# A change to a kernel

A Trainium2 kernel in raw Bass. Each change is traced through the code before it is run; then its result is given, and at the end why.

## The inputs

From the reference program:

~~~python
kernel_name = 'mk_xattn_seq_d4_seqx_r4_b56f73'
~~~

The reference program's inputs, by name, type and shape:

~~~text
x: float32 [4, 512, 512]
ctx_2048: float32 [4, 1601, 512]
mask_BxS2_bf1: bool [4, 1601]
mask_Bx1xSxS2_ff0: float32 [4, 1, 512, 1601]
mask_BxS2_ik0: int32 [4, 1601]
L0_xattn_ln1_w: float32 [512]
L0_xattn_ln1_b: float32 [512]
L0_xattn_ln2_w: float32 [512]
L0_xattn_ln2_b: float32 [512]
L0_xattn_maa_x: float32 [512]
L0_xattn_maa_w1: float32 [512, 160]
L0_xattn_maa_w2: float32 [5, 32, 512]
L0_xattn_maa_stack: float32 [5, 512]
L0_xattn_time_decay: float32 [512]
L0_xattn_decay_w1: float32 [512, 64]
L0_xattn_decay_w2: float32 [64, 512]
L0_xattn_faaaa: float32 [32, 16]
L0_xattn_Wr: float32 [512, 512]
L0_xattn_Wk: float32 [512, 512]
L0_xattn_Wv: float32 [512, 512]
L0_xattn_Wg: float32 [512, 512]
L0_xattn_Wo: float32 [512, 512]
L0_xattn_gn_w: float32 [512]
L0_xattn_gn_b: float32 [512]
L0_xattn_ffn_maa_k: float32 [512]
L0_xattn_ffn_maa_r: float32 [512]
L0_xattn_ffn_Wk: float32 [512, 512]
L0_xattn_ffn_Wr: float32 [512, 512]
L0_xattn_ffn_Wv: float32 [512, 512]
L1_xattn_Wq: float32 [512, 512]
L1_xattn_Wk: float32 [512, 512]
L1_xattn_Wv: float32 [512, 512]
L1_xattn_Wo: float32 [512, 512]
L1_xattn_ln_gamma: float32 [512]
L1_xattn_ln_beta: float32 [512]
L1_xattn_gate: float32 [1]
L2_xattn_Wq: float32 [512, 512]
L2_xattn_bq: float32 [512]
L2_xattn_Wk: float32 [512, 128]
L2_xattn_bk: float32 [128]
L2_xattn_Wv: float32 [512, 128]
L2_xattn_bv: float32 [128]
L2_xattn_Wo: float32 [512, 512]
L2_xattn_bo: float32 [512]
L2_xattn_gamma: float32 [512]
L2_xattn_beta: float32 [512]
L3_xattn_q_w: float32 [512, 512]
L3_xattn_q_b: float32 [512]
L3_xattn_kv_w: float32 [512, 1024]
L3_xattn_kv_b: float32 [1024]
L3_xattn_out_w: float32 [512, 512]
L3_xattn_out_b: float32 [512]
L3_xattn_postnorm_w: float32 [512]
L3_xattn_mlp_w1: float32 [512, 2048]
L3_xattn_mlp_b1: float32 [2048]
L3_xattn_mlp_w2: float32 [2048, 512]
L3_xattn_mlp_b2: float32 [512]
~~~

## The kernel

This version passes the check below. Parts that the changes do not touch are left out, as marked.

~~~python
from contextlib import ExitStack
import concourse.bass as bass
from concourse import mybir
F32, F16 = mybir.dt.float32, mybir.dt.float16
U8, I32 = mybir.dt.uint8, mybir.dt.int32
ALU, ACT, AX = mybir.AluOpType, mybir.ActivationFunctionType, mybir.AxisListType
P = 128
B, T, E = 4, 512, 512
C = E // P
S2 = 1601
KT = 512
FULL, TAIL = S2 // KT, S2 % KT
HS = 16
MASKED = 32768.0
QUAD = 4
class Phase:
    def __init__(self, nc, ctx, tag):
        self.nc, self.ctx, self.tag, self.sems = nc, ctx, tag, []
    def sb(self, name, shape, dt=F32):
        return self.ctx.enter_context(self.nc.sbuf_tensor(f"{self.tag}_{name}", shape, dt))
    def ps(self, name, shape, dt=F32):
        return self.ctx.enter_context(self.nc.psum_tensor(f"{self.tag}_{name}", shape, dt))
# ... lines 23 to 34 left out
class Chain:
    def __init__(self, eng, sem):
        self.eng, self.sem, self.n = eng, sem, 0
    def __call__(self, ins):
        ins.then_inc(self.sem, 1)
# ... lines 40 to 51 stand in the diff
        ins.then_inc(self.product, 1)
        self.j += 1
class Drains:
    def __init__(self, nc, act, psum, product, drained):
        self.nc, self.act, self.psum, self.product, self.drained, self.j = nc, act, psum, product, drained, 0
    def __call__(self, out, func, m=P, n=T, **kw):
        self.act.wait_ge(self.product, self.j + 1)
        self.nc.scalar.activation(out, self.psum[0:m, self.j % 8, 0:n], func, **kw).then_inc(self.drained, 1)
        self.j += 1
def bc(ap, n):
    return ap.unsqueeze(1).broadcast_to([ap.shape[0], n, ap.shape[1]])
# ... lines 63 to 71 left out
    ph = Phase(nc, ctx, "const")
# ... lines 73 to 81 left out
def rwkv_inputs(nc, w, k):
    with ExitStack() as ctx:
        ph = Phase(nc, ctx, "mix")
        W = {n: Halves(ph.sb(n + "h", [P, C, E], F16), ph.sb(n + "l", [P, C, E], F16)) for n in ("Wk", "Wv", "Wr", "Wg")}
        w1 = ph.sb("w1", [P, C, 160])
# ... lines 87 to 114 left out
        psum = ph.ps("psum", [P, 8, T])
        small, product, drained, step = ph.sem("small"), ph.sem("product"), ph.sem("drained"), ph.sem("step")
        vrounded, vsplit, vstored = ph.sem("vrounded"), ph.sem("vsplit"), ph.sem("vstored")
        wloaded = {n: ph.sem(f"{n}_loaded") for n in ("w1", "w2", "dw", "Wk", "Wv", "Wr", "Wg")}
# ... lines 119 to 157 left out
        ends, total = {}, 0
        for b, what, part in order():
# ... lines 160 to 163 left out
        with nc.Block() as block:
            @block.sync
            def _(sp):
# ... lines 167 to 188 left out
                load_weight("w1", w1[:], chunked(w["maa_w1"]))
# ... lines 190 to 227 left out
            def _(pe):
                group = Banks(nc, pe, psum, product, drained)
                def mix_two(i, j):
                    for c in range(C):
# ... lines 232 to 234 left out
                        for n in (i, j):
                            r = slice(32 * n, 32 * n + 32)
                            nc.tensor.matmul(psum[:, group.j % 8, :], w2[r, f], th[r, :], start=True, stop=True,
# ... lines 238 to 240 left out
                def square_means():
                    if group.j >= 8:
                        pe.wait_ge(drained, group.j - 7)
                    for j in range(T // P):
                        ins = nc.tensor.matmul(psum[:, group.j % 8, j:j + 1], sq[:, 0, j * P:(j + 1) * P], k["mean"][:, 0:1],
# ... lines 246 to 248 left out
                def spread_rows():
                    if group.j >= 8:
                        pe.wait_ge(drained, group.j - 7)
                    for j in range(T // P):
                        ins = nc.tensor.matmul(psum[:, group.j % 8, j * P:(j + 1) * P], rowinv[:, j:j + 1].broadcast_to([P, P]),
# ... lines 254 to 256 left out
                for b, what, part in order():
# ... lines 258 to 266 left out
                    elif what == "lora":
                        if b == 0:
                            pe.wait_ge(wloaded["w1"], 16)
                        pe.wait_ge(shifted, b + 1)
                        group([(w1[:, c, 0:P], u[:, c, :]) for c in range(C)])
                        group([(w1[:, c, P:160], u[:, c, :]) for c in range(C)], m=32)
# ... lines 273 to 294 left out
                    else:
# ... lines 296 to 302 left out
                        for o in part:
                            group(split_pairs([(W[weight][:, c, o * P:(o + 1) * P], half[i][:, c, :]) for c in range(C)]))
            @block.scalar
            def _(act):
                drain = Drains(nc, act, psum, product, drained)
# ... lines 308 to 410 left out
            def _(dve):
# ... lines 412 to 440 left out
                def centre(b):
                    dve.wait_ge(drained, ends[b, "mean"])
                    nc.vector.tensor_tensor(x[b % 2][:], x[b % 2][:], bc(mean[:], C), ALU.subtract).then_inc(centred, 1)
# ... lines 444 to 517 left out
def norm_products(k, pe, group, x, squares, squared, n=T):
# ... lines 519 to 526 left out
def norm_steps(nc, dve, link, x, mean, centred_x, std, gamma, beta, out, drained, centred, mean_at, std_at, done, n=T):
    dve.wait_ge(drained, mean_at)
    nc.vector.tensor_tensor(centred_x[:, :, 0:n], x[:, :, 0:n], bc(mean[:, 0:n], C), ALU.subtract).then_inc(centred, 1)
# ... lines 530 to 536 left out
def split_store(sp, sem, w, name, b, rows, hi, lo, cols=slice(0, T)):
    n = cols.stop - cols.start if isinstance(cols, slice) else T
    for part, half in (("hi", hi), ("lo", lo)):
        dst = w[name + part].rearrange("(b c p) t -> b p c t", b=B, p=P)[b]
        sp.dma_start(dst[:, :, cols], half[:, :, 0:n]).then_inc(sem, 16)
def rwkv_outputs(nc, w, k):
    with ExitStack() as ctx:
        ph = Phase(nc, ctx, "ffn")
        WEIGHTS = ("Wo0", "ffn_Wk", "ffn_Wv", "ffn_Wr", "Wq1")
        split = lambda n, shape: Halves(ph.sb(n + "h", shape, F16), ph.sb(n + "l", shape, F16))
        W = {n: split(n, [P, C, E]) for n in WEIGHTS}
# ... lines 548 to 557 left out
        psum = ph.ps("psum", [P, 8, T])
        small, rows, product, drained, step = (ph.sem(n) for n in ("small", "rows", "product", "drained", "step"))
# ... lines 560 to 611 left out
        ends, count = {}, 0
        for b, what, part in order():
# ... lines 614 to 617 left out
        with nc.Block() as block:
# ... lines 619 to 667 left out
            def _(pe):
                group = Banks(nc, pe, psum, product, drained)
# ... lines 670 to 743 left out
            def _(act):
                drain = Drains(nc, act, psum, product, drained)
# ... lines 746 to 933 left out
            def _(dve):
# ... lines 935 to 968 left out
                def centre(b):
                    dve.wait_ge(drained, ends[b, "mean"])
                    nc.vector.tensor_tensor(o[:], x[b % 2][:], bc(mean[:], C), ALU.subtract).then_inc(centred, 1)
# ... lines 972 to 979 left out
                def scale_rows(b):
                    dve.wait_ge(drained, ends[b, "spread"])
                    nc.vector.tensor_tensor(o[:], o[:], bc(std[:], C), ALU.mult).then_inc(scaled, 1)
# ... lines 983 to 1071 left out
WSCALE = 32.0
class Halves:
    def __init__(self, hi, lo):
        self.hi, self.lo = hi, lo
    def __getitem__(self, at):
        return Halves(self.hi[at], self.lo[at])
def split_pairs(pairs):
    return [p for l, r in pairs for p in ((l.hi, r.hi), (l.hi, r.lo), (l.lo, r.hi))]
class Stretch:
    def __init__(self, t):
        self.t, self.b, self.i = t, t // TILES, t % TILES
        self.t0 = self.i * KT
        self.n = min(KT, S2 - self.t0)
        self.width = [min(P, self.n - P * m) for m in range(-(-self.n // P))]
        full = self.n == KT
        self.first = PRELUDE + self.b * LOOP + self.i * LONG
        self.steps = LONG if full else LOOP - LONG * (TILES - 1)
# ... lines 1089 to 1116 left out
def scan_and_keys(nc, w, k):
    with ExitStack() as ctx:
        ph = Phase(nc, ctx, "scan")
        STEPS, AFTER = B * C * HS, 8
        SR, ZR, VR, CR, PB = 4, 8, 4, 3, 5
# ... lines 1122 to 1124 left out
        ends, when, cost, count = {}, {}, {}, 0
# ... lines 1126 to 1150 left out
        W = {n: Halves(ph.sb(n + "h", [P, C, m], F16), ph.sb(n + "l", [P, C, m], F16))
# ... lines 1152 to 1156 left out
        hi, lo = ([ph.sb(f"{n}{i}", [P, C, KT], F16) for i in range(2)] for n in ("hi", "lo"))
# ... lines 1158 to 1169 left out
        psum = ph.ps("psum", [P, CR, KT])
        first, ready, pickready = ph.sem("first"), ph.sem("ready"), ph.sem("pickready")
# ... lines 1172 to 1175 left out
        product, drained, copied = ph.sem("product"), ph.sem("drained"), ph.sem("copied")
# ... lines 1177 to 1191 left out
        with nc.Block() as block:
            @block.sync
            def _(sp):
# ... lines 1195 to 1252 left out
                for part in range(2):
                    of = w["c_sel"].rearrange("(h d) s p -> d h s p", d=HS)[0:8, :, 0:8, :]
                    sp.dma_start(picked[64 * part:64 * part + 64], of).then_inc(first, 16)
                sp.dma_start(s0[:], w["state"].rearrange("b (c p) d -> p (b c) d", p=P)).then_inc(first, 16)
                sp.dma_start(bonus[:], column(w["faaaa"])).then_inc(first, 16)
                for n in vec:
                    sp.dma_start(vec[n][:], w[n]).then_inc(first, 16)
                for n in row:
                    sp.dma_start(row[n][:], w[n].unsqueeze(0)).then_inc(first, 16)
# ... lines 1262 to 1284 left out
            def _(pe):
# ... lines 1286 to 1355 left out
                pe.wait_ge(first, 16 * 9)
# ... lines 1357 to 1664 left out
def attention(nc, w, k, layer, add=False):
# ... lines 1666 to 1673 left out
    WITH_ONES = layer == 2
    BANKS = 1 if WITH_ONES else 2
    RING1, RING2 = (4, 3) if WITH_ONES else (3, 3)
# ... lines 1677 to 1682 left out
    NB = 3
    OUTS = QUAD if dh < 32 else 1
    NP = 2 if WITH_ONES else 3
    PH = QUAD - 1
    PADDS, DADDS = PH * (NT - 1), NT - 1
    with ExitStack() as ctx:
        ph = Phase(nc, ctx, f"att{layer}{'m' if add else ''}")
# ... lines 1690 to 1695 left out
        part = ph.sb("part", [P, QUAD * C, PIECES])
# ... lines 1697 to 1700 left out
        scores1 = ph.ps("scores1", [P, RING1, T])
# ... lines 1702 to 1713 left out
        shifted, masked, exped, mixdone, evacuated, normed, stored, step = (
            ph.sem(n) for n in ("shifted", "masked", "exped", "mixdone", "evacuated", "normed", "stored", "step"))
# ... lines 1716 to 1759 left out
        def run(j, steps, left=None):
            left = left if left is not None else steps + 2
# ... lines 1762 to 1767 left out
            with nc.Block() as block:
# ... lines 1769 to 1806 left out
                def _(pe):
                    seen1 = 0
                    for s, (p2, p1, _) in enumerate(plan):
                        def pass1():
# ... lines 1811 to 1813 left out
                            for u in range(UNITS + 1):
                                n = seen1 * (UNITS + 1) + u
                                if n >= RING1:
                                    pe.wait_ge(reduced, n - RING1 + 1)
# ... lines 1818 to 1829 left out
                        if p2:
# ... lines 1831 to 1834 left out
                            def shift(kt, h):
                                n = (s * NT + kt) * QUAD + h
                                kw = min(P, NK - kt * P)
                                if n >= RING2:
                                    pe.wait_ge(masked if add else exped, n - RING2 + 1)
# ... lines 1840 to 1842 left out
                            def mix(t):
                                kw = min(P, NK - t * P)
                                pe.wait_ge(exped, (s * NT + t + 1) * QUAD)
# ... lines 1846 to 1885 left out
                def _(act):
                    for s, (p2, p1, _) in enumerate(plan):
                        def top_row():
# ... lines 1889 to 1892 left out
                            nc.scalar.activation(topT[:], scores1[0:QUAD * C, slot, 0:P], ACT.Identity).then_inc(rounded, 1)
                        for kt in range(NT if p2 else 0):
# ... lines 1895 to 1902 left out
                            for h in range(QUAD):
# ... lines 1904 to 1906 left out
                                nc.scalar.activation(prob[g % NP][0:kw, h, :], src[0:kw, n % RING2, :], ACT.Exp).then_inc(exped, 1)
# ... lines 1908 to 1912 left out
                def _(pool):
                    for g in range(0 if BANKS == 1 else steps * NT):
# ... lines 1915 to 1920 left out
                        for h in range(PH):
                            n = s * PADDS + (kt - 1) * PH + h
                            pool.wait_ge(exped, g * QUAD + h + 1)
# ... lines 1924 to 1929 left out
                def _(dve):
# ... lines 1931 to 1945 left out
                    def add_up(s, kt):
                        g, kw, h = s * NT + kt, min(P, NK - kt * P), QUAD - 1
                        dve.wait_ge(exped, (g + 1) * QUAD)
# ... lines 1949 to 1956 left out
                    for s, (p2, p1, _) in enumerate(plan):
                        def pass1():
                            for u in range(UNITS):
# ... lines 1960 to 1964 left out
                                if add:
                                    if n >= RING1:
                                        dve.wait_ge(reduced, n - RING1 + 1)
# ... lines 1968 to 1985 left out
                        if p2 and add:
# ... lines 1987 to 1989 left out
                            for kt in range(NT):
# ... lines 1991 to 1993 left out
                                for h in range(QUAD):
                                    n = (s * NT + kt) * QUAD + h
                                    dve.wait_ge(shifted, n + 1)
                                    if n >= RING2:
                                        dve.wait_ge(exped, n - RING2 + 1)
# ... lines 1999 to 2040 left out
def cross_attention(nc, w, k, layer):
# ... lines 2042 to 2045 left out
    N = B * C
    G = N * NT
# ... lines 2048 to 2053 left out
    RING1, RING2, NB, NP = 3, 3, 4, 5
# ... lines 2055 to 2075 left out
    with ExitStack() as ctx:
        ph = Phase(nc, ctx, f"att{layer}")
# ... lines 2078 to 2082 left out
        part = [ph.sb(f"part{i}", [P, QUAD * C, PIECES]) for i in range(2)]
# ... lines 2084 to 2093 left out
        scores1 = ph.ps("scores1", [P, RING1, T])
# ... lines 2095 to 2102 left out
        shifted, exped, mixdone, dendone, padded, totalled = (
            ph.sem(n) for n in ("shifted", "exped", "mixdone", "dendone", "padded", "totalled"))
        sumsout, denout, totalout = ph.sem("sumsout"), ph.sem("denout"), ph.sem("totalout")
# ... lines 2106 to 2111 left out
        with nc.Block() as block:
# ... lines 2113 to 2192 left out
            def _(pe):
# ... lines 2194 to 2203 left out
                def turn(q):
                    b = take(("top", q), rounded, q + 1)
                    pe.wait_ge(maxed, q + 1)
                    nc.tensor.transpose(scores1[0:QUAD * C, b, 0:P], top[q % 2][:], k["ident"][:]).then_inc(turned, 1)
# ... lines 2208 to 2223 left out
                def shift(s, kt, h):
                    n = (s * NT + kt) * QUAD + h
                    if n >= RING2:
                        pe.wait_ge(exped, n - RING2 + 1)
# ... lines 2228 to 2230 left out
                def mix(s, kt):
                    g = s * NT + kt
                    if kt == 0:
                        pe.wait_ge(vloaded[s % 2], 16 * VLOADS * (s // 2 + 1))
                        if s:
                            pe.wait_ge(sumsout, s)
                    pe.wait_ge(exped, (g + 1) * QUAD)
# ... lines 2238 to 2287 left out
            def _(act):
                def drain(s):
# ... lines 2290 to 2293 left out
                    nc.scalar.activation(sums_sb[i][:], sums[:], ACT.Identity).then_inc(sumsout, 1)
# ... lines 2295 to 2303 left out
                def drain_total(s):
                    act.wait_ge(totalled, s + 1)
                    nc.scalar.activation(total_sb[s % 2][:], scores1[:, bank["total", s], :], ACT.Identity).then_inc(totalout, 1)
                def round_top(q):
# ... lines 2308 to 2310 left out
                    nc.scalar.activation(topT[q % 2][:], scores1[0:QUAD * C, bank["top", q], 0:P], ACT.Identity).then_inc(rounded, 1)
# ... lines 2312 to 2315 left out
                for g in range(G):
# ... lines 2317 to 2329 left out
                    for h in range(QUAD):
                        n = g * QUAD + h
                        act.wait_ge(shifted, n + 1)
                        nc.scalar.activation(prob[g % NP][0:kw(kt), h, :], scores2[0:kw(kt), n % RING2, :], ACT.Exp).then_inc(exped, 1)
# ... lines 2334 to 2341 left out
            def _(pool):
# ... lines 2343 to 2348 left out
                def normalise(s):
                    i = s % 2
                    pool.wait_ge(broadcast, 16 * (s + 1))
                    pool.wait_ge(sumsout, s + 1)
# ... lines 2353 to 2355 left out
                for g in range(G):
# ... lines 2357 to 2364 left out
                    pool.wait_ge(exped, g * QUAD + heads.stop)
# ... lines 2366 to 2375 left out
            def _(dve):
# ... lines 2377 to 2382 left out
                def reduce(p):
# ... lines 2384 to 2388 left out
                    nc.vector.reduce_max(part[q % 2][:, hc, piece:piece + 1], scores1[:, bank["piece", p], 0:PIECE], AX.X).then_inc(reduced, 1)
# ... lines 2390 to 2410 left out
def queries_and_grouped(nc, w, k):
    dh, NK = HS, S2
    NT = -(-NK // P)
    N = B * 8
    G = N * NT
    HALF = [("hi", "hi"), ("hi", "lo"), ("lo", "hi")]
    TOP = len(HALF) * dh
    SIDES, EACH = 2, QUAD // 2
# ... lines 2419 to 2421 left out
    RING1, RING2, NB, NP = 2, 3, 4, 4
# ... lines 2423 to 2435 left out
    ends = {}
    for e, (what, b) in enumerate(order()):
        ends[what, b] = (e + 1) * C
# ... lines 2439 to 2446 left out
    with ExitStack() as ctx:
        ph = Phase(nc, ctx, "att2")
# ... lines 2449 to 2452 left out
        part = [ph.sb(f"part{i}", [P, SIDES, EACH * C, PIECES]) for i in range(2)]
# ... lines 2454 to 2463 left out
        W = {n: split(n + "_", [P, C, E]) for n in WEIGHTS}
# ... lines 2465 to 2469 left out
        scores1 = ph.ps("scores1", [P, RING1, SIDES, T])
        lower = ph.ps("lower", [P, RING2 + 1, T])
        scores2, sums = lower[:, 0:RING2, :], lower[:, RING2, :]
        small, wloaded = ph.sem("small"), [ph.sem(f"wloaded{i}") for i in range(2)]
        product, drained, step = ph.sem("product"), ph.sem("drained"), ph.sem("step")
# ... lines 2475 to 2483 left out
        shifted, exped, mixdone, sumsout = (ph.sem(n) for n in ("shifted", "exped", "mixdone", "sumsout"))
# ... lines 2485 to 2489 left out
        with nc.Block() as block:
            @block.sync
            def _(sp):
# ... lines 2493 to 2525 left out
                def fold(s):
                    i = s % 2
                    sp.wait_ge(sumsout, s + 1)
# ... lines 2529 to 2597 left out
            def _(pe):
# ... lines 2599 to 2608 left out
                def turn(q):
                    b = take(("top", q), rounded, q + 1)
                    pe.wait_ge(maxed, q + 1)
                    nc.tensor.transpose(scores1[0:QUAD * C, b, 0, 0:P], top[q % 2][:], k["ident"][:]).then_inc(turned, 1)
# ... lines 2613 to 2631 left out
                def shift(s, kt, h):
                    n = (s * NT + kt) * QUAD + h
                    if n >= RING2:
                        pe.wait_ge(exped, n - RING2 + 1)
# ... lines 2636 to 2639 left out
                def mix(s, kt, side):
# ... lines 2641 to 2645 left out
                    if kt == 0:
                        pe.wait_ge(vloaded[s % 2], 16 * VLOADS * (s // 2 + 1))
                        if s:
                            pe.wait_ge(sumsout, s)
                    pe.wait_ge(exped, (g + 1) * QUAD)
# ... lines 2651 to 2655 left out
                def project(j, weight, src, i):
                    if j > RING2:
                        pe.wait_ge(drained, j - RING2)
                    for c in range(C):
# ... lines 2660 to 2662 left out
                        three = split_pairs([(W[weight][:, c, i * P:(i + 1) * P], src[:, c, :])])
# ... lines 2664 to 2706 left out
            def _(act):
                def drain(s):
# ... lines 2709 to 2713 left out
                    nc.scalar.activation(sums_sb[i][:], sums[:], ACT.Identity).then_inc(sumsout, 1)
                def round_top(q):
# ... lines 2716 to 2718 left out
                    nc.scalar.activation(topT[q % 2][:], scores1[0:QUAD * C, bank["top", q], 0, 0:P], ACT.Identity).then_inc(rounded, 1)
# ... lines 2720 to 2743 left out
                for what, b in order():
# ... lines 2745 to 2752 left out
                    for c in range(C):
                        act.wait_ge(product, j + 1)
                        if what == "out":
                            nc.scalar.activation(y[:, c, :], lower[:, j % (RING2 + 1), :], ACT.Identity, scale=gate[:]).then_inc(drained, 1)
                        else:
                            nc.scalar.activation(query[:, c, :], lower[:, j % (RING2 + 1), :], ACT.Identity,
# ... lines 2759 to 2772 left out
                for g in range(G):
# ... lines 2774 to 2778 left out
                    for h in range(QUAD):
                        n = g * QUAD + h
                        act.wait_ge(shifted, n + 1)
                        nc.scalar.activation(prob[g % NP][0:kw(kt), h, :], scores2[0:kw(kt), n % RING2, :], ACT.Exp).then_inc(exped, 1)
# ... lines 2783 to 2787 left out
            def _(pool):
                def normalise(s):
                    i = s % 2
                    pool.wait_ge(broadcast, 16 * (s + 1))
                    pool.wait_ge(sumsout, s + 1)
# ... lines 2793 to 2802 left out
            def _(dve):
                def reduce(p):
# ... lines 2805 to 2809 left out
                    nc.vector.reduce_max(part[q % 2][:, :, ec, piece], scores1[:, bank["unit", p], :, 0:PIECE], AX.X).then_inc(reduced, 1)
# ... lines 2811 to 2863 left out
                for g in range(G):
# ... lines 2865 to 2886 left out
    for part in ("hi", "lo"):
# ... lines 2888 to 2895 left out
        for part in ("hi", "lo"):
            dram(f"q{j}{part}", [B * E, T], F16)
    for j, rows in ((1, E), (2, P), (3, E)):
        for part in ("hi", "lo"):
            dram(f"k{j}{part}", [B * rows, S2], F16)
    for part in ("hi", "lo"):
# ... lines 2902 to 2910 left out
def between_1_2(nc, w, k):
    with ExitStack() as ctx:
        ph = Phase(nc, ctx, "mid1")
        W = {n: ph.sb(n, [P, C, E]) for n in ("Wo1", "Wq2")}
# ... lines 2915 to 2918 left out
        psum = ph.ps("psum", [P, 8, T])
        small, wloaded = ph.sem("small"), [ph.sem(f"wloaded{i}") for i in range(2)]
        product, drained, step = ph.sem("product"), ph.sem("drained"), ph.sem("step")
# ... lines 2922 to 2930 left out
        ends, count = {}, 0
# ... lines 2932 to 2934 left out
        with nc.Block() as block:
# ... lines 2936 to 2961 left out
            def _(pe):
                group = Banks(nc, pe, psum, product, drained)
# ... lines 2964 to 2977 left out
            def _(act):
                drain = Drains(nc, act, psum, product, drained)
# ... lines 2980 to 3010 left out
class Tail:
    def __init__(self, nc, ctx):
        ph = Phase(nc, ctx, "tail")
# ... lines 3014 to 3019 stand in the diff
    layer, latents = 3, T
    NK = latents + S2
    NT = -(-NK // P)
    N = B * C
    G = N * NT
# ... lines 3025 to 3030 left out
    RING1, RING2, NB, NP = 3, 3, 4, 5
# ... lines 3032 to 3039 left out
    counts_at = {max(kt for _, kt in units): j for j, units in enumerate(counts)}
    def counts_to_free(kt):
        return max([j + 1 for j, units in enumerate(counts) if min(t for _, t in units) <= kt], default=0)
# ... lines 3043 to 3062 left out
    ends, count = {}, 0
    for what, b, *part in order():
        count += 1 if what in ("mean", "std") else len(part[0]) if part else C
        ends[what, b] = count
# ... lines 3067 to 3074 left out
    with ExitStack() as ctx:
        ph = Phase(nc, ctx, f"att{layer}")
        with ExitStack() as early:
            K = [Phase(nc, early, f"att{layer}").sb(f"k{i}", [P, QUAD, NK], F16) for i in range(2)]
        tail = keep()
        Q = [ph.sb(f"q{i}", [P, QUAD, T], F16) for i in range(NB)]
        part = [ph.sb(f"part{i}", [P, QUAD * C, PIECES]) for i in range(2)]
# ... lines 3082 to 3084 left out
        with ExitStack() as first:
            mid = Phase(nc, first, "mid2")
            split = lambda n, shape: Halves(mid.sb(n + "h", shape, F16), mid.sb(n + "l", shape, F16))
            W = {n: split(n, [P, C, E]) for n in ("Wo2", "q_w3", "k_w3", "v_w3")}
# ... lines 3089 to 3091 left out
            hi, lo = ([mid.sb(f"{n}{i}", [P, C, T], F16) for i in range(2)] for n in ("hi", "lo"))
# ... lines 3093 to 3107 left out
        traw, te = ph.sb("traw", [P, C, E]), ph.sb("te", [P, C, T])
        with ExitStack() as early:
            tos = Halves(*(Phase(nc, early, f"att{layer}").sb(f"tos{n}", [P, C, T], F16) for n in "hl"))
# ... lines 3111 to 3119 stand in the diff
        whigh, wlow, ohigh, osplit, yscaled, xhigh, xsplit = (
            ph.sem(n) for n in ("whigh", "wlow", "ohigh", "osplit", "yscaled", "xhigh", "xsplit"))
        oloaded, xstored = ([ph.sem(f"{n}{i}") for i in range(2)] for n in ("oloaded", "xstored"))
# ... lines 3123 to 3131 left out
        shifted, exped, mixdone, dendone, padded, totalled = (
            ph.sem(n) for n in ("shifted", "exped", "mixdone", "dendone", "padded", "totalled"))
        sumsout, denout, totalout = ph.sem("sumsout"), ph.sem("denout"), ph.sem("totalout")
# ... lines 3135 to 3140 left out
        twhigh, twlow, tohigh, tosplit, tproduct, tdrained, tresidual, tsquared, ttotalled, tscaled, tyhigh, tnormed, tstep = (
            ph.sem(n) for n in ("twhigh", "twlow", "tohigh", "tosplit", "tproduct", "tdrained", "tresidual", "tsquared",
                                "ttotalled", "tscaled", "tyhigh", "tnormed", "tstep"))
        recips = w["recips"]
        bank = {}
        with nc.Block() as block:
            @block.sync
            def _(sp):
# ... lines 3149 to 3169 left out
                def load_keys(s):
# ... lines 3171 to 3174 left out
                    for n, (qp, kp) in enumerate(HALF):
# ... lines 3176 to 3261 left out
                def start_tail():
                    sp.dma_start(traw[:], chunked(w["out_w3"])).then_inc(traised[0], 16)
                    for i in range(2):
                        sp.wait_ge(stored[i], 16 * C // 2)
                    sp.dma_start(te[:], rows_of(w["o3"], 0)).then_inc(toloaded, 16)
                    for n in tvec:
                        sp.dma_start(tvec[n][:], w[n]).then_inc(tsmall, 16)
                def load_tail():
                    sp.wait_ge(shifted, (N - 2) * NT * QUAD)
                    sp.dma_start(tail.x3[:], rows_of(w["x3"], 0)).then_inc(txloaded, 16)
                for s in range(N):
# ... lines 3273 to 3276 left out
                    if s == N - 1:
                        sp.wait_ge(twlow, C)
                        sp.dma_start(traw[:], chunked(w["mlp_w13"])[:, :, 0:E]).then_inc(traised[1], 16)
# ... lines 3280 to 3298 left out
            def _(pe):
                freed, taken = {}, 0
                def take(what, sem, value):
                    nonlocal taken
                    b = taken % RING1
# ... lines 3304 to 3309 left out
                def turn(q):
                    b = take(("top", q), rounded, q + 1)
                    pe.wait_ge(maxed, q + 1)
                    nc.tensor.transpose(scores1[0:QUAD * C, b, 0:P], top[q % 2][:], k["ident"][:]).then_inc(turned, 1)
                def pass1():
                    due = 0
                    for p in range(N * UNITS):
# ... lines 3317 to 3325 left out
                        nc.tensor.matmul(scores1[:, b, 0:PIECE], Q[i][0:TOP, h, c * P:(c + 1) * P], K[i][0:TOP, h, k0:k0 + PIECE],
# ... lines 3327 to 3331 left out
                def shift(s, kt, h):
                    n = (s * NT + kt) * QUAD + h
                    if n >= RING2:
                        pe.wait_ge(exped, n - RING2 + 1)
# ... lines 3336 to 3338 left out
                def mix(s, kt):
                    g = s * NT + kt
                    if kt == 0:
                        pe.wait_ge(vloaded[s % 2], 16 * VLOADS * (s // 2 + 1))
                        if s:
                            pe.wait_ge(sumsout, s)
                    pe.wait_ge(exped, (g + 1) * QUAD)
# ... lines 3346 to 3350 left out
                def count(s, j):
                    if j == 0 and s:
                        pe.wait_ge(denout, s)
                    for at, (h, t) in enumerate(counts[j]):
# ... lines 3355 to 3358 left out
                def total(s):
                    b = take(("total", s), totalout, s + 1)
                    pe.wait_ge(padded, (s + 1) * PADDS)
                    for h in range(QUAD):
                        ins = nc.tensor.matmul(scores1[32 * h:32 * h + 32, b, :], k["ones"][:, 0:32], acc[s % 2][:, h, :],
# ... lines 3364 to 3367 left out
                def group(pairs):
                    nonlocal issued, j
                    if j >= RING0:
                        pe.wait_ge(drained, j - RING0 + 1)
                    for i, (left, right) in enumerate(pairs):
                        ins = nc.tensor.matmul(lower[:, j % RING0, :], left, right, start=i == 0, stop=i == len(pairs) - 1)
# ... lines 3374 to 3378 left out
                def project(b, weight, src, part=range(C)):
                    if b == 0:
                        pe.wait_ge(wlow, list(W).index(weight) + 1)
                    for i in part:
                        group(split_pairs([(W[weight][:, c, i * P:(i + 1) * P], src[:, c, :]) for c in range(C)]))
                for what, b, *part in order():
# ... lines 3385 to 3398 left out
                    else:
                        if b == 0:
                            pe.wait_ge(wlow, 4)
                        for i in range(C):
                            group(split_pairs([(xs[b % 2][:, c, i * P:(i + 1) * P], W["v_w3"][:, c, :]) for c in range(C)]))
                def tail_out(i):
                    if i == 0:
                        pe.wait_ge(twlow, C)
                        pe.wait_ge(tosplit, C)
                    b = take(("tail", i), tdrained, i + 1)
                    pairs = split_pairs([(tail.wo[:, c, i * P:(i + 1) * P], tos[:, c, :]) for c in range(C)])
                    for n, (left, right) in enumerate(pairs):
                        ins = nc.tensor.matmul(scores1[:, b, :], left, right, start=n == 0, stop=n == len(pairs) - 1)
                    ins.then_inc(tproduct, 1)
                def tail_std():
                    pe.wait_ge(ttotalled, 1)
                    b = take(("tail", C), tdrained, C + 1)
                    nc.tensor.matmul(scores1[:, b, :], k["mean"][:], tsq[:, 0, :], start=True, stop=True).then_inc(tproduct, 1)
                pe.wait_ge(drained, GROUPS)
                for g in range(G + LAG):
                    s, kt = divmod(g, NT)
                    if g < G:
# ... lines 3421 to 3432 left out
                    while g < G and issued < pieces_by(g):
# ... lines 3434 to 3439 left out
                    if s == N - 1 and kt == TAIL_STD:
                        tail_std()
# ... lines 3442 to 3447 stand in the diff
                    i = s % 2
                    act.wait_ge(mixdone, (s + 1) * NT)
                    if s >= 2:
                        act.wait_ge(normed, s - 1)
                    nc.scalar.activation(sums_sb[i][:], sums[:], ACT.Identity).then_inc(sumsout, 1)
# ... lines 3453 to 3461 left out
                def drain_total(s):
                    act.wait_ge(totalled, s + 1)
                    nc.scalar.activation(total_sb[s % 2][:], scores1[:, bank["total", s], :], ACT.Identity).then_inc(totalout, 1)
                def round_top(q):
# ... lines 3466 to 3468 left out
                    nc.scalar.activation(topT[q % 2][:], scores1[0:QUAD * C, bank["top", q], 0:P], ACT.Identity).then_inc(rounded, 1)
                rounds = at = 0
                def drain_group(dst, func, **kw):
                    nonlocal rounds, at
                    act.wait_ge(product, at + 1)
                    nc.scalar.activation(dst, lower[:, at % RING0, :], func, **kw).then_inc(drained, 1)
# ... lines 3475 to 3540 left out
                def tail_weight_high(c):
                    act.wait_ge(traised[0], 16)
                    nc.scalar.activation(tail.wo.hi[:, c, :], traw[:, c, :], ACT.Identity, scale=WSCALE).then_inc(twhigh, 1)
                def tail_out_high(c):
                    act.wait_ge(toloaded, 16)
                    nc.scalar.activation(tos.hi[:, c, :], te[:, c, :], ACT.Identity).then_inc(tohigh, 1)
                def tail_drain(c):
                    act.wait_ge(tproduct, c + 1)
# ... lines 3549 to 3551 left out
                    nc.scalar.activation(te[:, c, :], scores1[:, bank["tail", c], :], ACT.Identity, scale=1.0 / WSCALE,
                                         bias=tvec["out_b3"][:, c:c + 1]).then_inc(tdrained, 1)
                def tail_square(c):
                    act.wait_ge(tresidual, c + 1)
                    act.wait_ge(tproduct, C)
                    nc.scalar.activation(tsq[:, c, :], te[:, c, :], ACT.Square).then_inc(tsquared, 1)
# ... lines 3558 to 3570 stand in the diff
                act.wait_ge(qstored, 32 * B)
                act.wait_ge(kstored, 32 * B)
                act.wait_ge(vstored, 16 * C * B)
                for g in range(G):
# ... lines 3575 to 3587 left out
                    for h in range(QUAD):
                        n = g * QUAD + h
                        act.wait_ge(shifted, n + 1)
                        nc.scalar.activation(prob[g % NP][0:kw(kt), h, :], scores2[0:kw(kt), n % RING2, :], ACT.Exp).then_inc(exped, 1)
# ... lines 3592 to 3600 left out
                        for c in range(2, C):
                            tail_out_high(c)
                    if s == N - 1 and kt - 1 in TAIL_OUT:
# ... lines 3604 to 3613 stand in the diff
                def fold_sums(s):
                    i = s % 2
                    pool.wait_ge(gathered, 80 * (s + 1))
# ... lines 3617 to 3619 left out
                def normalise(s):
                    i = s % 2
                    pool.wait_ge(broadcast, 16 * (s + 1))
                    pool.wait_ge(sumsout, s + 1)
# ... lines 3624 to 3626 left out
                for g in range(G):
# ... lines 3628 to 3632 left out
                    if kt == 0:
                        continue
                    heads = summed_heads(kt)
                    pool.wait_ge(exped, g * QUAD + heads.stop)
# ... lines 3637 to 3646 left out
            def _(dve):
                for i in range(2):
                    nc.vector.memset(K[i][MASK:MASK + 1, :, 0:latents], 0.0).then_inc(cleared, 1)
                def reduce(p):
# ... lines 3651 to 3655 left out
                    nc.vector.reduce_max(part[q % 2][:, hc, piece:piece + 1], scores1[:, bank["piece", p], 0:PIECE], AX.X).then_inc(reduced, 1)
# ... lines 3657 to 3666 left out
                    nc.vector.reciprocal(recip[i][:], folded[i][:, 0, :]).then_inc(inverted, 1)
                link = Chain(dve, step)
                def tail_weight_low(c):
# ... lines 3670 to 3675 stand in the diff
                def tail_residual(c):
                    dve.wait_ge(tdrained, c + 1)
                    dve.wait_ge(txloaded, 16)
                    nc.vector.tensor_tensor(te[:, c, :], te[:, c, :], tail.x3[:, c, :], ALU.add).then_inc(tresidual, 1)
                tlink = Chain(dve, tstep)
                def tail_total():
                    dve.wait_ge(tsquared, C)
                    tlink(nc.vector.tensor_tensor(tsq[:, 0:2, :], tsq[:, 0:2, :], tsq[:, 2:C, :], ALU.add))
                    nc.vector.tensor_tensor(tsq[:, 0, :], tsq[:, 0, :], tsq[:, 1, :], ALU.add).then_inc(ttotalled, 1)
# ... lines 3685 to 3694 stand in the diff
                def weight_low(j):
                    n, stage = stages[j]
# ... lines 3697 to 3704 left out
                def finish_dense(what, b):
# ... lines 3706 to 3711 left out
                    elif what == "mean":
                        nc.vector.tensor_tensor(y[:], x[:], bc(mean[:], C), ALU.subtract).then_inc(centred, 1)
                        dve.wait_ge(squared, b + 1)
                        total_chunks(sq)
                    elif what == "std":
                        dve.wait_ge(squared, b + 1)
                        link(nc.vector.reciprocal(std[:], std[:]))
                        nc.vector.tensor_tensor(y[:], y[:], bc(std[:], C), ALU.mult).then_inc(yscaled, 1)
# ... lines 3720 to 3769 left out
                for g in range(G):
# ... lines 3771 to 3782 left out
                        for c in range(C):
                            tail_weight_low(c)
# ... lines 3785 to 3801 stand in the diff
        w1, w2 = [tail.w1] + [half(f"w1_{j}", [P, C, E]) for j in range(1, PARTS)], half("w2", [P, F, E])
        stage = [ph.sb(f"stage{i}", [P, C, E]) for i in range(2)]
        vec = {n: ph.sb(n, [P, m]) for n, m in (("mlp_b13", F), ("out_b3", C), ("postnorm_w3", C), ("mlp_b23", C))}
        o, x3 = [ph.sb(f"o{i}", [P, C, T]) for i in range(2)], [tail.x3, ph.sb("x3_1", [P, C, T])]
        os_, h = half("os", [P, C, T]), half("h", [P, F, T])
# ... lines 3807 to 3813 stand in the diff
        oloaded, xloaded = ([ph.sem(f"{n}loaded{i}") for i in range(2)] for n in ("o", "x"))
        ohigh, osplit, residual, squared, totalled, scaled, yhigh, normed, hsplit, summed = (
# ... lines 3816 to 3819 left out
        for j in range(1, PARTS):
            pieces.append((w1[j], chunked(w["mlp_w13"])[:, :, j * E:(j + 1) * E]))
# ... lines 3822 to 3824 left out
        def order():
            for b in range(B):
                yield b, "w1", range(F)
# ... lines 3828 to 3833 left out
        ends, count = {}, 0
        for b, what, part in order():
            count += len(part)
            ends[b, what] = count
        with nc.Block() as block:
            @block.sync
            def _(sp):
# ... lines 3841 to 3863 left out
                    if b + 2 < B:
                        load(b + 2)
                for i in range(2):
# ... lines 3867 to 3873 stand in the diff
                        for i in part:
                            group(split_pairs([(wo[:, c, i * P:(i + 1) * P], os_[:, c, :]) for c in range(C)]))
                    elif what == "std":
                        pe.wait_ge(totalled, b)
                        group([(k["mean"][:], sq[:, 0, :])])
                    elif what == "w1":
# ... lines 3880 to 3886 stand in the diff
                    else:
                        if b == 0:
                            pe.wait_ge(wlow, len(pieces))
                        pe.wait_ge(hsplit, F * (b + 1))
                        for i in part:
                            group(split_pairs([(w2[:, f, i * P:(i + 1) * P], h[:, f, :]) for f in range(F)]))
            @block.scalar
            def _(act):
# ... lines 3895 to 3902 stand in the diff
                    return ins
                def weight_high(n):
                    act.wait_ge(staged[n % 2], 16 * (n // 2 + 1))
                    nc.scalar.activation(pieces[n][0].hi[:], stage[n % 2][:], ACT.Identity, scale=WSCALE).then_inc(whigh, 1)
# ... lines 3907 to 3913 stand in the diff
                    if what == "out":
                        if b >= 2:
                            act.wait_ge(summed, b - 1)
# ... lines 3917 to 3927 left out
                    elif what == "w1":
# ... lines 3929 to 3944 left out
            def _(dve):
# ... lines 3946 to 3963 left out
                def normalise(b):
                    dve.wait_ge(drained, ends[b, "std"])
                    link(nc.vector.reciprocal(std[:], std[:]))
                    nc.vector.tensor_tensor(x[:], x[:], bc(std[:], C), ALU.mult).then_inc(scaled, 1)
# ... lines 3968 to 3971 left out
                def hidden_low(b, f):
                    n = F * b + f
                    dve.wait_ge(drained, ends[b, "w1"] - F + f + 1)
# ... lines 3975 to 4021 left out
def layout(inputs):
# ... lines 4023 to 4053 left out
    for j, n in enumerate("kv"):
# ... lines 4055 to 4080 left out
~~~

## The check

Each version is built for the chip and then run in the instruction-level simulator with its race detector on. The run must end, and the outputs must be finite and agree with the reference within bounds. A version can fail by a data race, a semaphore race, a deadlock, NaN or inf, wrong values, a read of memory that it has not written, or a refusal by the build. The simulator fills memory that was never written with NaN and refuses most reads of bytes that still belong to an earlier tile.

## Change 1, to the kernel above

~~~diff
--- before.py
+++ after.py
@@ -40,12 +40,13 @@
         self.n += 1
         self.eng.wait_ge(self.sem, self.n)
 class Banks:
-    def __init__(self, nc, pe, psum, product, drained):
-        self.nc, self.pe, self.psum, self.product, self.drained, self.j = nc, pe, psum, product, drained, 0
+    def __init__(self, nc, pe, psum, product, drained, first=0, given=0):
+        self.nc, self.pe, self.psum, self.product, self.drained, self.j = nc, pe, psum, product, drained, given
+        self.first = first
     def __call__(self, pairs, m=P, n=T):
         if self.j >= 8:
             self.pe.wait_ge(self.drained, self.j - 7)
-        out = self.psum[0:m, self.j % 8, 0:n]
+        out = self.psum[0:m, (self.j + self.first) % 8, 0:n]
         last = len(pairs) - 1
         for i, (lhsT, rhs) in enumerate(pairs):
             ins = self.nc.tensor.matmul(out, lhsT, rhs, start=i == 0, stop=i == last)
@@ -3014,6 +3015,7 @@
         half = lambda n: Halves(ph.sb(n + "h", [P, C, E], F16), ph.sb(n + "l", [P, C, E], F16))
         self.wo, self.w1, self.y = half("wo"), half("w1"), half("y")
         self.x3 = ph.sb("x3", [P, C, T])
+        self.psum = ph.ps("psum", [P, 8, T])
         self.rest = ph.sb("rest", [P, 320], F32)
 def latents_and_attention(nc, w, k, keep):
     dh = 32
@@ -3111,9 +3113,8 @@
         tsq = ph.sb("tsq", [P, C, T])
         tstd = ph.sb("tstd", [P, T])
         tvec = {n: ph.sb("t" + n, [P, C]) for n in ("out_b3", "postnorm_w3")}
-        scores1 = ph.ps("scores1", [P, RING1, T])
         RING0 = RING2 + 2
-        lower = ph.ps("lower", [P, RING0, T])
+        scores1, lower = tail.psum[:, 0:RING1, :], tail.psum[:, RING1:RING1 + RING0, :]
         scores2, sums, den = lower[:, 0:RING2, :], lower[:, RING2, :], lower[:, RING2 + 1, :]
         small, product, drained, step = ph.sem("small"), ph.sem("product"), ph.sem("drained"), ph.sem("step")
         wloaded = {n: ph.sem(f"{n}_loaded") for n in W}
@@ -3442,6 +3443,17 @@
                 for _ in one:
                     pass
                 total(N - 1)
+                pe.wait_ge(twlow, 2 * C)
+                pe.wait_ge(exped, G * QUAD)
+                pe.wait_ge(sumsout, N)
+                for i in range(C):
+                    for c in range(C):
+                        pe.wait_ge(tnormed, c + 1)
+                        three = split_pairs([(tail.w1[:, c, i * P:(i + 1) * P], tail.y[:, c, :])])
+                        for n, (left, right) in enumerate(three):
+                            ins = nc.tensor.matmul(lower[:, i, :], left, right, start=c == 0 and n == 0,
+                                                   stop=c == C - 1 and n == len(three) - 1)
+                    ins.then_inc(tproduct, 1)
             @block.scalar
             def _(act):
                 def drain(s):
@@ -3558,13 +3570,14 @@
                 def tail_root():
                     act.wait_ge(tproduct, C + 1)
                     nc.scalar.activation(tstd[:], scores1[:, bank["tail", C], :], ACT.Sqrt, bias=k["eps6"][:]).then_inc(tdrained, 1)
-                def tail_high():
-                    act.wait_ge(tscaled, 1)
-                    for c in range(C):
+                def tail_high(part):
+                    for c in part:
+                        act.wait_ge(tscaled, c + 1)
                         nc.scalar.activation(tail.y.hi[:, c, :], te[:, c, :], ACT.Identity,
                                              scale=tvec["postnorm_w3"][:, c:c + 1]).then_inc(tyhigh, 1)
+                def tail_next_high(c):
                     act.wait_ge(traised[1], 16)
-                    nc.scalar.activation(tail.w1.hi[:], traw[:], ACT.Identity, scale=WSCALE).then_inc(twhigh, 1)
+                    nc.scalar.activation(tail.w1.hi[:, c, :], traw[:, c, :], ACT.Identity, scale=WSCALE).then_inc(twhigh, 1)
                 act.wait_ge(halved, 2 * B)
                 for i in range(2):
                     act.wait_ge(xstored[i], 16 * B // 2)
@@ -3604,10 +3617,13 @@
                         tail_drain(TAIL_OUT.index(kt - 1))
                     if s == N - 1 and kt - 5 in TAIL_OUT:
                         tail_square(TAIL_OUT.index(kt - 5))
+                    if s == N - 1 and 12 <= kt < 12 + C:
+                        tail_next_high(kt - 12)
                 tail_root()
                 drain(N - 1)
+                tail_high(range(0, 2))
                 drain_total(N - 1)
-                tail_high()
+                tail_high(range(2, C))
                 add_bias(N - 1)
             @block.gpsimd
             def _(pool):
@@ -3670,6 +3686,10 @@
                     dve.wait_ge(twhigh, c + 1)
                     nc.vector.scalar_tensor_tensor(tail.wo.lo[:, c, :], traw[:, c, :], WSCALE, tail.wo.hi[:, c, :],
                                                    ALU.mult, ALU.subtract).then_inc(twlow, 1)
+                def tail_next_low(c):
+                    dve.wait_ge(twhigh, C + c + 1)
+                    nc.vector.scalar_tensor_tensor(tail.w1.lo[:, c, :], traw[:, c, :], WSCALE, tail.w1.hi[:, c, :],
+                                                   ALU.mult, ALU.subtract).then_inc(twlow, 1)
                 def tail_out_low(c):
                     dve.wait_ge(tohigh, c + 1)
                     nc.vector.tensor_tensor(tos.lo[:, c, :], te[:, c, :], tos.hi[:, c, :], ALU.subtract).then_inc(tosplit, 1)
@@ -3685,10 +3705,11 @@
                 def tail_scale():
                     dve.wait_ge(tdrained, C + 1)
                     tlink(nc.vector.reciprocal(tstd[:], tstd[:]))
-                    nc.vector.tensor_tensor(te[:], te[:], bc(tstd[:], C), ALU.mult).then_inc(tscaled, 1)
+                    for c in range(C):
+                        nc.vector.tensor_tensor(te[:, c, :], te[:, c, :], tstd[:], ALU.mult).then_inc(tscaled, 1)
                 def tail_low():
                     for c in range(C):
-                        dve.wait_ge(tscaled, 1)
+                        dve.wait_ge(tscaled, c + 1)
                         dve.wait_ge(tyhigh, c + 1)
                         nc.vector.scalar_tensor_tensor(tail.y.lo[:, c, :], te[:, c, :], tvec["postnorm_w3"][:, c:c + 1],
                                                        tail.y.hi[:, c, :], ALU.mult, ALU.subtract).then_inc(tnormed, 1)
@@ -3785,17 +3806,18 @@
                     if s == N - 2 and kt == NT - 1:
                         for c in range(C):
                             tail_out_low(c)
+                for c in range(C):
+                    tail_next_low(c)
                 tail_scale()
+                tail_low()
                 invert(N - 1)
-                tail_low()
-                dve.wait_ge(twhigh, C + 1)
-                nc.vector.scalar_tensor_tensor(tail.w1.lo[:], traw[:], WSCALE, tail.w1.hi[:], ALU.mult, ALU.subtract).then_inc(twlow, 1)
         ph.renew()
 def final(nc, w, k, out, tail):
     with ExitStack() as ctx:
         ph = Phase(nc, ctx, "mlp")
         F = 4 * E // P
         PARTS = 4
+        GIVEN, FIRST_BANK = C, 3
         WEIGHT_AT = {0: 0, 1: 1, 4: 2, 6: 3, 9: 4, 11: 5, 13: 6}
         half = lambda n, shape: Halves(ph.sb(n + "h", shape, F16), ph.sb(n + "l", shape, F16))
         wo, y = tail.wo, tail.y
@@ -3807,7 +3829,7 @@
         x, sq, e = (ph.sb(n, [P, C, T]) for n in ("x", "sq", "e"))
         hf = [ph.sb(f"hf{i}", [P, T]) for i in range(4)]
         std = ph.sb("std", [P, T])
-        psum = ph.ps("psum", [P, 8, T])
+        psum = tail.psum
         small, product, drained, step = ph.sem("small"), ph.sem("product"), ph.sem("drained"), ph.sem("step")
         staged = [ph.sem(f"staged{i}") for i in range(2)]
         whigh, wlow = ph.sem("whigh"), ph.sem("wlow")
@@ -3867,7 +3889,7 @@
                     sp.wait_ge(stored[i], 16 * B // 2)
             @block.tensor
             def _(pe):
-                group = Banks(nc, pe, psum, product, drained)
+                group = Banks(nc, pe, psum, product, drained, FIRST_BANK, GIVEN)
                 for b, what, part in order():
                     if what == "out":
                         pe.wait_ge(osplit, b)
@@ -3880,7 +3902,9 @@
                         if b:
                             pe.wait_ge(normed, C * b)
                         for i in part:
-                            if b == 0 and i >= C:
+                            if b == 0 and i < GIVEN:
+                                continue
+                            if b == 0:
                                 pe.wait_ge(wlow, i // C)
                             cols = slice(i % C * P, (i % C + 1) * P)
                             group(split_pairs([(w1[i // C][:, c, cols], y[:, c, :]) for c in range(C)]))
@@ -3895,8 +3919,9 @@
                 j = 0
                 def drain(out, func, then=True, **kw):
                     nonlocal j
-                    act.wait_ge(product, j + 1)
-                    ins = nc.scalar.activation(out, psum[:, j % 8, :], func, **kw)
+                    if j >= GIVEN:
+                        act.wait_ge(product, j + 1 - GIVEN)
+                    ins = nc.scalar.activation(out, psum[:, (j + FIRST_BANK) % 8, :], func, **kw)
                     if then:
                         ins.then_inc(drained, 1)
                         j += 1
@@ -3907,7 +3932,7 @@
                 def o_high(b):
                     act.wait_ge(oloaded[b % 2], 16 * ((b + 1) // 2))
                     if b >= 2:
-                        act.wait_ge(product, ends[b - 1, "out"])
+                        act.wait_ge(product, ends[b - 1, "out"] - GIVEN)
                     nc.scalar.activation(os_.hi[:], o[b % 2][:], ACT.Identity).then_inc(ohigh, 1)
                 act.wait_ge(small, 16 * len(vec))
                 for b, what, part in order():
~~~

### Trace

1. Hunks in order.
- `Banks` gains `first` and `given`: j starts at `given`, and the bank is `(j + first) % 8`.
- `Tail` gains `psum` [P, 8, T].
- In `latents_and_attention`, `scores1` and `lower` become slices of it: banks 0..2 and 3..7.
- PE appends four 12-matmul groups into `lower[:, i, :]`, incrementing `tproduct`.
- `tail_high(part)` waits per chunk; `tail_next_high(c)` moves the w1 high half to kt 12..15 of the last s.
- ACT's ending splits `tail_high` around `drain_total`.
- DVE gets `tail_next_low(c)`, a per-chunk `tail_scale`, and `invert(N - 1)` last.
- `final` takes `tail.psum`, GIVEN = 4, FIRST_BANK = 3, skips i < 4 for b = 0, and shifts its `product` waits.

2. PSUM space. One bank per partition is 2 KiB, and T fp32 is 512·4 = 2048 bytes. `Tail.psum` takes all 8 banks. Before, RING1 + RING0 = 3 + 5 = 8 banks were taken in the same function, so nothing else held PSUM there. `final` also took 8 and now takes none. An 8-bank tensor held by `Tail` collides only with another `ps(...)`, and the three printed ones, `scores1` and `lower` in `latents_and_attention` and `psum` in `final`, are removed. The slices keep each bank index whole, so no matmul output crosses a bank.

3. Do the new groups overwrite banks still being read? `lower[:, i, :]` for i = 0..3 covers scores2 banks 0, 1, 2 and `sums` at `lower[:, RING2, :]`, RING2 = 3. The scores2 readers are ACT's Exp, each `then_inc(exped, 1)`; `pe.wait_ge(exped, G * QUAD)` is the count after the last one. The sums reader is `drain(s)`, incrementing `sumsout`, and `pe.wait_ge(sumsout, N)` covers s = N-1. `den` is lower 4, untouched. ACT's `drain_total` reads a scores1 bank, physical 0..2, while PE writes physical 3..6. These are different banks, so no collision follows under the Trainium skill's PSUM page, which forbids two engines in one bank and quadrant.

4. Accumulation flags. For i = 0, start holds only at c = 0, n = 0; stop only at c = 3, n = 2. Each i has its own bank and finishes before i + 1 starts, so one group's start cannot clear another's bits. The operand order of `split_pairs` matches what the skipped `group(...)` computed, w1 hi/lo by y hi/lo, fp16 in SBUF.

5. Are w1 and y complete when read? `twlow`: four from `tail_weight_low`, four from `tail_next_low`, total 8 = 2 * C. The older waits at C are met by the first four, since all are issued by DVE in order. `twhigh` likewise: `tail_next_low(c)` waits C + c + 1, and ACT gives 5..8 at kt 12..15. NK = 512 + 1601 = 2113, so NT = 17 and kt 15 exists. Each low half implies its high half. For y, `tnormed` c + 1 follows `tyhigh` c + 1, covering both halves of chunk c.

6. Is memory under `tail.w1` still live at kt 12? K is allocated in `early` and released before `keep()`, so tail may lie over K. K takes 2·4·2113·2 = 33808 bytes; wo, w1, y, x3 take 4·8192 and rest 1280, together 34048. If laid in that order, w1 spans 8192..16384, inside K[0] (0..16904). Taking K's index as s % NB with NB = 4, K[0] last serves s = 12. ACT reaching kt 12 of s = 15 has passed `act.wait_ge(shifted, n + 1)` for s = 15 kt 0..11, and matmuls complete in order, so every s = 12 read is done. The PSUM line in `Tail` leaves the SBUF layout unmoved.

7. traw. SP does `sp.wait_ge(twlow, C)` before the second load, so both readers of the first contents are finished. `traised[1]` at 16 gates each `tail_next_high`; DVE is gated through `twhigh`. Could ACT's new wait at kt 12 stop SP from reaching that load? The load sits in SP's s == N-1 trip; lines 3273 to 3276 before it and the rest of the N-2 trip are left out. If one needed ACT work beyond kt 12 of s = 15 there would be a cycle; the printed lines show none. This stays open.

8. Ending order, looked at for a cycle. ACT: root, drain(N-1), high 0..1, drain_total, high 2..3, add_bias. DVE: next_low 0..3, scale, low 0..3, invert. DVE's low(2) needs `tyhigh` 3, which needs `drain_total`, which needs `totalled` N, from PE's `total(N - 1)`, issued before the new PE waits. `total` needs `padded` and bank release: its bank comes from a drain, `tdrained` 3 from `tail_drain`, which ACT runs in its loop, before its ending. `drain(N - 1)` needs `normed` 14 at most, hence not the last invert. Nothing visible before `add_bias` needs `invert(N - 1)`. It terminates.

9. Chunked scale. `tlink(reciprocal)` waits for its own completion, then four multiplies read tstd and rewrite te chunk c, each incrementing `tscaled`. ACT waits c + 1 and DVE's low waits c + 1, so the count names exactly the chunk read; DVE completes in order. tstd is [P, T], te[:, c, :] is [P, T]: shapes agree. `tproduct` goes 1..5 for the old groups, then 6..9; the largest wait is C + 1 = 5, and the later increments cannot precede `tnormed`.

10. `final`, banks by hand. Given j = 0..3 maps to (j + 3) % 8 = 3, 4, 5, 6, matching physical lower 0..3. The first issued group is j = 4, bank 7, `product` becomes 1; ACT at j = 4 waits 4 + 1 - 4 = 1. At j = 8 the bank is 11 % 8 = 3 and PE waits `drained` 1, the drain of j = 0. At j = 15 the bank is 2, waiting `drained` 8, the drain of j = 7 in bank (7+3)%8 = 2. Both sides use the same map, and it persists for b = 3.

11. ACT at j = 0..3 waits on nothing: the values come from the previous Block, whose end separates them. Order starts with `yield b, "w1", range(F)` for b = 0, so those four drains are indeed w1 outputs 0..3. `drained` still counts given groups, so `ends[...]` in DVE's waits remains right. With `then=False`, j stays and the same bank is reread before the increment.

12. Other `product` waits in `final`: `o_high` waits ends[b-1, "out"] - 4, which is the count after the last out group. No other wait on `product` is printed there; left-out lines cannot be judged. The wlow wait for i = 4..15 is i // 4 = 1..3, as before, and w1[0] is tail.w1, finished earlier.

13. Weighing. Bank map, counts and reuse guards all agree. The riskiest new access is PE writing the old `sums` and scores2 banks, closed by `pe.wait_ge(sumsout, N)` and `pe.wait_ge(exped, G * QUAD)`. The leftover doubt is the earlier wait on `traised[1]` against unseen SP lines, a possible deadlock with no printed support. The forecast is that the version passes.

Verdict before the run: it passes the check (chance of passing: 84 in 100).

### Result

The version passed the check. It also gave the right result on a Trainium2 chip.

## Why change 1 passed

A near version read memory that it had not written, or went out of bounds:

~~~text
RuntimeError: Attempt to read data for psum tensor mlp_psum (id: 18) accessed memory that's potentially conflicting with
  - att3_lower (line 22, 
~~~

From that version to this one:

~~~diff
--- before.py
+++ after.py
@@ -3016,4 +3016,5 @@
         self.wo, self.w1, self.y = half("wo"), half("w1"), half("y")
         self.x3 = ph.sb("x3", [P, C, T])
+        self.psum = ph.ps("psum", [P, 8, T])
         self.rest = ph.sb("rest", [P, 320], F32)
 def latents_and_attention(nc, w, k, keep):
@@ -3113,7 +3114,6 @@
         tstd = ph.sb("tstd", [P, T])
         tvec = {n: ph.sb("t" + n, [P, C]) for n in ("out_b3", "postnorm_w3")}
-        scores1 = ph.ps("scores1", [P, RING1, T])
         RING0 = RING2 + 2
-        lower = ph.ps("lower", [P, RING0, T])
+        scores1, lower = tail.psum[:, 0:RING1, :], tail.psum[:, RING1:RING1 + RING0, :]
         scores2, sums, den = lower[:, 0:RING2, :], lower[:, RING2, :], lower[:, RING2 + 1, :]
         small, product, drained, step = ph.sem("small"), ph.sem("product"), ph.sem("drained"), ph.sem("step")
@@ -3830,5 +3830,5 @@
         hf = [ph.sb(f"hf{i}", [P, T]) for i in range(4)]
         std = ph.sb("std", [P, T])
-        psum = ph.ps("psum", [P, 8, T])
+        psum = tail.psum
         small, product, drained, step = ph.sem("small"), ph.sem("product"), ph.sem("drained"), ph.sem("step")
         staged = [ph.sem(f"staged{i}") for i in range(2)]
~~~

The easiest place to break was the handover of four finished groups across two functions. ACT's first drains in `final`, j = 0..3, read banks (j + 3) % 8 = 3, 4, 5, 6 without a `product` wait and without any matmul of `final` having written them. Their data come from `nc.tensor.matmul(lower[:, i, :], ...)` in `latents_and_attention`, where `lower` starts at bank RING1 = 3.

That is sound because both functions use one live tensor: `self.psum = ph.ps("psum", [P, 8, T])`, the slices `tail.psum[:, RING1:RING1 + RING0, :]`, and `psum = tail.psum`.

The near version had the separate tensors `att3_lower` and `mlp_psum`. Its message refuses a read of `mlp_psum` as conflicting with `att3_lower`. Likely this is the j = 0 drain, since the given groups are the only ones `final` reads before writing; the message does not name the instruction.

The deciding rule comes from the check and the message: most reads, under a new tensor, of bytes that still belong to an earlier one are refused. A rule of the chip it is not: per the skill's PSUM page, nothing resets PSUM data within a process. No chip run of the near version is shown here.

Before the overwrite, `pe.wait_ge(exped, G * QUAD)` and `pe.wait_ge(sumsout, N)` protect the old contents of banks 3 to 6.

The trace in hindsight. Steps 10 and 11 decided it: given banks 3..6 match `lower` 0..3, and their values come from the earlier Block. What went unsaid is why the shared tensor matters: step 2 treated it as a space question only, and although steps 10 and 11 traced the bytes of the first four drains to `lower`, no step asked whether the reading tensor owns them. The result settles step 7's open doubt: no deadlock through the left-out `sp` lines. Step 6 rested on a guess, "If laid in that order", and on an unseen K index; the pass does not confirm that layout. Step 12 left unseen `product` waits open, and no fault arose from them in the check or the chip run. Step 11 also assumed, without a printed line, that the Block's end orders the two functions.

To carry over. When a change lets one function read results that an earlier function left in PSUM, check that both use the same live tensor, that both map group to bank alike, and that the bank's former readers are waited for before it is overwritten.
